# A change to a kernel

A Trainium2 kernel in Tile. Each change is traced through the code before it is run; then its result is given, and at the end why.

## The inputs

The reference program's inputs, by name, type and shape:

~~~text
x: float32 [2, 128, 256, 256]
L0_conv_W_qkv: float32 [384, 128]
L0_conv_W_out: float32 [128, 128]
L0_conv_rel_height: float32 [23, 32]
L0_conv_rel_width: float32 [23, 32]
L1_conv_w1: float32 [128, 128, 5, 1]
L1_conv_w3: float32 [128, 1, 3, 1]
L1_conv_w4: float32 [128, 3, 1, 8]
~~~

## The kernel

This version passes the check below. Parts that the changes do not touch are left out, as marked.

~~~python
from contextlib import ExitStack
import numpy as np
import concourse.bass as bass
import concourse.tile as tile
from concourse import mybir
from concourse._compat import with_exitstack
F32 = mybir.dt.float32
I32 = mybir.dt.int32
AF = mybir.ActivationFunctionType
ALU = mybir.AluOpType
AX = mybir.AxisListType
PSUM = bass.MemoryType.PSUM
DRAM = bass.MemoryType.DRAM
PE = mybir.EngineType.PE
P = 128
W = 256
HEADS = 4
DH = 32
NREL = 23
SCALE = DH ** -0.5
NEG = -1.0e30
NPAIR = 16
XC = 131
XW = 272
DEN_LOW, DEN_HIGH = 1.0e-24, 1.0e36
def host_constants():
    ident = np.eye(P, dtype=np.float32)
    gavg = np.zeros((P, P), np.float32)
    for g in range(P // 4):
        gavg[4 * g : 4 * g + 4, 4 * g : 4 * g + 4] = 0.25
    kb = np.zeros((HEADS, 32, 6, 10), np.float32)
    for c in range(10):
        kb[:, c, :, c] = 1.0
# ... lines 34 to 36 left out
    kb[:, 17, :, :4] = NEG
    flag = np.zeros((2, 4 * NPAIR * 4, 2, 4), np.float32)
    flag[0, :, 0] = 1.0
    flag[1, :, 1] = 1.0
    hot = np.zeros((HEADS, 32, 64), np.float32)
    for key in range(64):
        j, i = divmod(key, 6)
        if key < 60:
            if j < 6:
# ... lines 46 to 48 left out
            hot[:, 12 + i, key] = 1.0
        hot[:, 18, key] = 0.0 if j < 6 else NEG
        hot[:, 19, key] = 0.0 if 4 <= j < 10 else NEG
    keep = np.zeros((HEADS, 32, 2, 2), np.float32)
    for e in range(2):
        keep[:, 6 * e : 6 * e + 6, e, 0] = 1.0
# ... lines 55 to 57 left out
    for ch in range(P):
        sel[:, ch % 8, ch] = 1.0
    return {
        "c_ident": ident,
        "c_sel": sel.reshape(P, P),
        "c_gavg": gavg,
        "c_kb": kb.reshape(P, 60),
        "c_flag": flag.reshape(2, 4 * NPAIR, 32),
        "c_hot": hot.reshape(P, 64),
        "c_keep": keep.reshape(P, 4),
    }
class Norms:
    def __init__(self, nc, glob, small, gavg, ns):
        self.nc, self.glob, self.small, self.gavg, self.ns = nc, glob, small, gavg, ns
    def new(self, name, tag):
        return self.glob.tile([P, self.ns * 4, 6], F32, tag=tag, name=name)
    def chunk(self, st, n, t):
        for c in range(t.shape[1] // 2):
            self.nc.vector.bn_stats(
                st[:, n + c, :], t[:, 2 * c : 2 * c + 2, :].rearrange("p a w -> p (a w)")
            )
    def group(self, st, ps_pool, name):
        nc, glob, small, gavg = self.nc, self.glob, self.small, self.gavg
        mv = small.tile([P, 2], F32, tag="mv", name=f"mv_{name}")
        nc.vector.bn_aggr(mv, st.rearrange("p n k -> p (n k)"))
        pm = ps_pool.tile([P, 512], F32, tag="pj", name=f"pm_{name}")
        nc.tensor.matmul(pm[:, 0:1], gavg, mv[:, 0:1], start=True, stop=True)
        mean = glob.tile([P, 1], F32, tag=f"mean_{name}", name=f"mean_{name}")
        nc.vector.tensor_copy(mean, pm[:, 0:1])
        d = small.tile([P, 1], F32, tag="d", name=f"d_{name}")
        nc.vector.tensor_sub(d, mv[:, 0:1], mean)
        q = small.tile([P, 1], F32, tag="q", name=f"q_{name}")
        nc.vector.tensor_mul(q, d, d)
        nc.vector.tensor_add(q, q, mv[:, 1:2])
        pv = ps_pool.tile([P, 512], F32, tag="pj", name=f"pv_{name}")
        nc.tensor.matmul(pv[:, 0:1], gavg, q, start=True, stop=True)
        v = small.tile([P, 1], F32, tag="v", name=f"v_{name}")
        nc.vector.tensor_scalar(v, pv[:, 0:1], 1e-5, None, ALU.add)
        sd = small.tile([P, 1], F32, tag="sd", name=f"sd_{name}")
        nc.scalar.activation(sd, v, AF.Sqrt)
        r0 = small.tile([P, 1], F32, tag="r0", name=f"r0_{name}")
# ... lines 99 to 102 left out
        rstd = glob.tile([P, 1], F32, tag=f"rstd_{name}", name=f"rstd_{name}")
        nc.vector.reciprocal(rstd, r0)
        return mean, rstd
def attention_fast(tc, io, x1_d, norm, st_x, st_y, tags, ends):
    nc = tc.nc
    x = io["x"]
    NB, _, H, _ = x.shape
    NS = H // 8
    NU = 2 * NB * NS
    with ExitStack() as l0:
        cst = l0.enter_context(tc.tile_pool(name="f_cst", bufs=1))
        ps_pj = l0.enter_context(tc.tile_pool(name="f_pj", bufs=4, space=PSUM))
        ps_s = l0.enter_context(tc.tile_pool(name="f_s", bufs=1, space=PSUM))
        def cload(name, src, shape):
            t = cst.tile(shape, F32, tag=f"f_{name}", name=f"f_{name}")
            nc.sync.dma_start(t, src)
            return t
        wqkvT = cload("wqkvT", io["w_qkvT"], [P, 3 * P])
        woT = cload("woT", io["w_outT"], [P, P])
        hot = cload("hot", io["c_hot"], [P, 64])
        keep = cload("keep", io["c_keep"], [P, 4])
        wq_s = cst.tile([P, P], F32, tag="f_wq_s", name="f_wq_s")
        nc.scalar.mul(wq_s, wqkvT[:, 0:P], SCALE)
        wkT = wqkvT[:, P : 2 * P]
        wvT = wqkvT[:, 2 * P : 3 * P]
        xn = [cst.tile([P, 2, 2, XC, 6], F32, tag=f"f_xn{i}", name=f"f_xn{i}") for i in range(2)]
        kt = [
            [cst.tile([P, 2, XC, 6], F32, tag=f"f_kt{r}{i}", name=f"f_kt{r}{i}") for i in range(2)]
            for r in range(2)
        ]
        vt = cst.tile([P, NPAIR, HEADS, 2, 33], F32, tag="f_vt", name="f_vt")
        sc = [ps_s.tile([P, 512], F32, tag=f"s{h}", name=f"f_s{h}") for h in range(HEADS)]
        xq = cst.tile([P, 4, 4, 4, 2 * NPAIR], F32, tag="f_xq", name="f_xq")
        wb = cst.tile([P, 4, 4, HEADS, 32], F32, tag="f_wb", name="f_wb")
        for i in range(2):
            nc.gpsimd.memset(xn[i], 0.0)
            for r in range(2):
                nc.gpsimd.memset(kt[r][i], 0.0)
        nc.gpsimd.memset(vt, 0.0)
        for c in range(2):
            nc.gpsimd.memset(vt[64 * c : 64 * c + 64, :, :, c, 32:33], 1.0)
        nc.gpsimd.memset(wb, 0.0)
        with ExitStack() as setup:
            sp = setup.enter_context(tc.tile_pool(name="f_setup", bufs=6))
            wq_nat = sp.tile([P, P], F32, tag="wq_nat", name="f_wq_nat", bufs=1)
            nc.sync.dma_start(wq_nat, io["w_q"])
            relT = sp.tile([P, 2 * NREL], F32, tag="relT", name="f_relT", bufs=1)
            nc.sync.dma_start(relT, io["relT"])
            g_rel = sp.tile([P, HEADS, 2 * NREL], F32, tag="g_rel", name="f_g_rel", bufs=1)
            for h in range(HEADS):
                pg = ps_pj.tile([P, 512], F32, tag="pj", name=f"f_pg_{h}")
                nc.tensor.matmul(
                    pg[:, : 2 * NREL], wq_nat[32 * h : 32 * h + 32, :],
                    relT[32 * h : 32 * h + 32, :], start=True, stop=True,
                )
                nc.scalar.mul(g_rel[:, h, :], pg[:, : 2 * NREL], SCALE)
            for t in range(4):
                o = 11 - 2 * t
                nc.scalar.copy(wb[:, t, 0, :, 0:6], g_rel[:, :, o : o + 11 : 2])
                nc.scalar.copy(wb[:, t, 0, :, 6:12], g_rel[:, :, o : o + 11 : 2])
                for t1 in range(1, 4):
                    nc.scalar.copy(wb[:, t, t1, :, 0:12], wb[:, t, 0, :, 0:12])
                o = NREL + 11 - 2 * t
                for t2 in range(4):
                    nc.scalar.copy(wb[:, t2, t, :, 12:18], g_rel[:, :, o : o + 11 : 2])
            for s in range(NS):
                t = sp.tile([P, 8, W], F32, tag="sx", name=f"f_sx_0_{s}")
                nc.sync.dma_start(t, x[0, :, 8 * s : 8 * s + 8, :])
                norm.chunk(st_x[0], 4 * s, t)
        rawp = l0.enter_context(tc.tile_pool(name="f_raw", bufs=4))
        x1p = l0.enter_context(tc.tile_pool(name="f_x1", bufs=2))
        wk = l0.enter_context(tc.tile_pool(name="f_wk", bufs=2))
        raws, norms, qs, cfs, pts, ots, rcs = ({} for _ in range(7))
        def stats_chunk(b, c):
            t = rawp.tile([P, 4, W], F32, tag="sx", name=f"f_sx_{b}_{c}", bufs=2)
            nc.sync.dma_start(t, x[b, :, 4 * c : 4 * c + 4, :])
            norm.chunk(st_x[b], 2 * c, t)
        def load_rows(k):
            b, s = divmod(k, NS)
            t = rawp.tile([P, 10, W], F32, tag="raw", name=f"f_raw_{k}")
            n = min(10, H - 8 * s)
            nc.sync.dma_start(t[:, 0:n, :], x[b, :, 8 * s : 8 * s + n, :])
            raws[k] = t
        def normalise(k):
            b, s = divmod(k, NS)
            if s == 0:
                norms[b] = norm.group(st_x[b], ps_pj, f"x{b}")
                st_y[b] = norm.new(f"st_y{b}", tags[(2 * b + 2) % 3])
                if b + 1 < NB:
                    st_x[b + 1] = norm.new(f"st_x{b + 1}", tags[(2 * b + 1) % 3])
            mean, rstd = norms[b]
            cur, prev = xn[k % 2], xn[(k + 1) % 2]
            cells = cur.rearrange("p r c j i -> p (r c) j i")
            if s == 0:
                nc.gpsimd.memset(cells[:, :, :, 0:1], 0.0)
                lo = 0
            else:
                nc.gpsimd.tensor_copy(
                    cells[:, :, :, 0:2], prev.rearrange("p r c j i -> p (r c) j i")[:, :, :, 4:6]
                )
                lo = 1
            hi = min(10, H - 8 * s) // 2
            rows = raws[k].rearrange("p (i r) (j c) -> p c r j i", r=2, c=2)
            for c in range(2):
                nc.vector.tensor_scalar(
                    cur[:, :, c, 1:129, 1 + lo : 1 + hi], rows[:, c, :, :, lo:hi], mean, rstd,
                    ALU.subtract, ALU.mult,
                )
            if hi < 5:
                nc.gpsimd.memset(cells[:, :, :, 1 + hi : 6], 0.0)
            by_place = cells[:, :, 1:129, 1:5].rearrange("p a (m b) i -> p b i a m", b=4)
            for t2 in range(4):
                nc.gpsimd.tensor_copy(xq[:, t2], by_place[:, t2])
        def keys(u):
            k, r = divmod(u, 2)
            s = k % NS
            cur, prev, xt = kt[r][k % 2], kt[r][(k + 1) % 2], xn[k % 2]
            def part(c, lo, hi):
                n = hi - lo
                pk = ps_pj.tile([P, 512], F32, tag="pj", name=f"f_pk_{u}_{c}_{lo}")
                nc.tensor.matmul(
                    pk[:, : n * P], wkT, xt[:, r, c, 1:129, lo:hi], start=True, stop=True
                )
                nc.scalar.copy(
                    cur[:, c, 1:129, lo:hi], pk[:, : n * P].rearrange("p (j i) -> p j i", i=n)
                )
            if s > 0:
                nc.gpsimd.tensor_copy(cur[:, :, :, 0:2], prev[:, :, :, 4:6])
            parts = [(c, 0, 2) for c in range(2)] if s == 0 else []
            return [lambda p=p: part(*p) for p in parts + [(c, 2, 6) for c in range(2)]]
        def queries(u):
            k, r = divmod(u, 2)
            q = wk.tile([P, 2, 512], F32, tag="q", name=f"f_q_{u}")
            qs[u] = q
            def part(c):
                pq = ps_pj.tile([P, 512], F32, tag="pj", name=f"f_pq_{u}_{c}")
                nc.tensor.matmul(
                    pq, wq_s, xn[k % 2][:, r, c, 1:129, 1:5], start=True, stop=True
                )
                nc.scalar.copy(q[:, c, :], pq)
            return [lambda c=c: part(c) for c in range(2)]
        def coefficients(k, t2):
            if t2 == 0:
                cfs[k] = wk.tile([P, 4, NPAIR, 2, 4, 4], F32, tag="cf", name=f"f_cf_{k}")
            cf = cfs[k].rearrange("p a n e b t -> p e b t (a n)")
            bank = []
            def part(t1):
                if t1 == 0:
                    bank.append(ps_pj.tile([P, 512], F32, tag="pj", name=f"f_pa_{k}_{t2}"))
                pa = bank[0]
                nc.tensor.matmul(
                    pa[:, P * t1 : P * t1 + P], wb[:, t2, t1].rearrange("p h x -> p (h x)"),
                    xq[:, t2, t1].rearrange("p a m -> p (a m)"), start=True, stop=True,
                )
                if t1 == 3:
                    by_e = pa.rearrange("p (t m e) -> p e t m", t=4, e=2)
                    nc.scalar.activation(
                        cf[:, 0, t2], by_e[:, 0], AF.Identity, bias=keep[:, 1:2], scale=keep[:, 0:1]
                    )
                    nc.vector.tensor_scalar(
                        cf[:, 1, t2], by_e[:, 1], keep[:, 2:3], keep[:, 3:4], ALU.mult, ALU.add
                    )
            return [lambda t=t: part(t) for t in range(4)]
        def values(u, j):
            k, r = divmod(u, 2)
            xt = xn[k % 2].rearrange("p r c j i -> p r c (j i)")
            bank = []
            def part(n):
                if n == 0:
                    bank.append(ps_pj.tile([P, 512], F32, tag="pj", name=f"f_pv_{u}_{j}"))
                pv = bank[0]
                for c in range(2):
                    o = 48 * (4 * j + n)
                    nc.tensor.matmul(
                        pv[64 * c : 64 * c + 64, P * n : P * n + P], xt[:, r, c, o : o + 64], wvT,
                        start=True, stop=True,
                    )
                if n == 3:
                    for c in range(2):
                        rows = slice(64 * c, 64 * c + 64)
                        (nc.vector.tensor_copy if c else nc.scalar.copy)(
                            vt[rows, 4 * j : 4 * j + 4, :, c, 0:32],
                            pv[rows].rearrange("p (n h d) -> p n h d", n=4, h=HEADS),
                        )
            return [lambda n=n: part(n) for n in range(4)]
        def biases(u):
            k, r = divmod(u, 2)
            for h in range(HEADS):
                rows = slice(32 * h, 32 * h + 32)
                for c in range(2):
                    nc.tensor.matmul(
                        sc[h][64 * c : 64 * c + 64, :], hot[rows, :],
                        cfs[k].rearrange("p a n e b t -> p a (n e b t)")[rows, 2 * r + c],
                        start=True, stop=False, skip_group_check=True,
                    )
        def scores(u, half):
            k, r = divmod(u, 2)
            keys_k = kt[r][k % 2].rearrange("p c j i -> p c (j i)")
            for n in range(8 * half, 8 * half + 8):
                for h in range(HEADS):
                    rows = slice(32 * h, 32 * h + 32)
                    for c in range(2):
                        nc.tensor.matmul(
                            sc[h][64 * c : 64 * c + 64, 32 * n : 32 * n + 32],
                            keys_k[rows, c, 48 * n : 48 * n + 64], qs[u][rows, c, 32 * n : 32 * n + 32],
                            start=False, stop=n == NPAIR - 1, skip_group_check=True,
                        )
            if half:
                pts[u] = wk.tile([P, HEADS, 512], F32, tag="p", name=f"f_p_{u}", bufs=1)
                for h in range(HEADS):
                    nc.scalar.activation(pts[u][:, h], sc[h], AF.Exp)
        def attend(u):
            p = pts.pop(u)
            on = wk.tile([P, 2, NPAIR, 32], F32, tag="on", name=f"f_on_{u}", bufs=1)
            k, r = divmod(u, 2)
            if r == 0:
                rcs[0] = wk.tile([P, 2, NPAIR, 2, 1], F32, tag="rc", name=f"f_rc_{k}")
            for lo, hi in ((0, 6), (6, 11), (11, NPAIR)):
                bank = ps_pj.tile([P, 512], F32, tag="pj", name=f"f_o_{u}_{lo}")
                po = bank[:, 0 : 66 * (hi - lo)].rearrange("p (n c d) -> p n c d", c=2, d=33)
                for n in range(lo, hi):
                    for h in range(HEADS):
                        nc.tensor.matmul(
                            po[32 * h : 32 * h + 32, n - lo], p[:, h, 32 * n : 32 * n + 32],
                            vt[:, n, h], start=True, stop=True,
                        )
                rc = rcs[0][:, r, lo:hi]
                nc.vector.reciprocal(rc, po[:, :, :, 32:33])
                nc.vector.tensor_tensor(
                    on[:, :, lo:hi].rearrange("p c n d -> p n c d"), po[:, :, :, 0:32],
                    rc.to_broadcast([P, hi - lo, 2, 32]), ALU.mult,
                )
            for c in range(2):
                ot = wk.tile([P, 512], F32, tag=f"ot{c}", name=f"f_ot_{u}_{c}", bufs=1)
                nc.vector.transpose(ot, on[:, c].rearrange("p n d -> p (n d)"))
                ots[u, c] = ot
            if r == 1:
                flat = rcs[0].rearrange("p a b c d -> p (a b c d)")
                ok = wk.tile([P, 4 * NPAIR], F32, tag="ok", name=f"f_ok_{k}")
                nc.vector.tensor_scalar(ok, flat, 1.0 / DEN_HIGH, None, ALU.is_ge)
                nc.vector.scalar_tensor_tensor(ok, flat, 1.0 / DEN_LOW, ok, ALU.is_le, ALU.mult)
                nc.vector.tensor_reduce(ends[:, k : k + 1], ok, AX.X, ALU.min)
        def project(u):
            k, r = divmod(u, 2)
            b, s = divmod(k, NS)
            x1 = x1p.tile([P, 4, W], F32, tag="x1", name=f"f_x1_{u}")
            for c in range(2):
                py = ps_pj.tile([P, 512], F32, tag="pj", name=f"f_py_{u}_{c}")
                nc.tensor.matmul(py, woT, ots.pop((u, c)), start=True, stop=True)
                nc.vector.tensor_tensor(
                    x1[:, :, c:W:2], py.rearrange("p (m t) -> p t m", t=4), raws[k][:, r:8:2, c:W:2],
                    ALU.add,
                )
            nc.gpsimd.dma_start(x1_d[b][s][:, r:8:2, :], x1)
            norm.chunk(st_y[b], 4 * s + 2 * r, x1)
            if r == 1:
                del raws[k]
        def emit(parts):
            for f in parts:
                f()
        load_rows(0)
        load_rows(1)
        with tc.manual_schedule(engines={PE}):
            normalise(0)
            emit(keys(0) + queries(0))
            for t2 in range(4):
                emit(coefficients(0, t2))
            for u in range(NU + 1):
                k, r = divmod(u, 2)
                b, s = divmod(k, NS)
                if u == NU:
                    project(u - 1)
                    break
                more = k + 1 < NB * NS
                if r == 0:
                    if k + 2 < NB * NS:
                        load_rows(k + 2)
                    if more:
                        normalise(k + 1)
                if b + 1 < NB and s + 1 < NS:
                    stats_chunk(b + 1, 2 * s + r)
                    if u < 2:
                        stats_chunk(b + 1, 2 * NS - 2 + u)
                biases(u)
                scores(u, 0)
                for j in range(4):
                    emit(values(u, j))
                scores(u, 1)
                if u + 1 < NU:
                    emit(keys(u + 1))
                if u > 0:
                    project(u - 1)
                attend(u)
                if more:
                    emit(coefficients(k + 1, 2 * r) + coefficients(k + 1, 2 * r + 1))
                if u + 1 < NU:
                    emit(queries(u + 1))
                del qs[u]
def convolutions_fast(tc, io, x1_d, norm, st_y, out):
    nc = tc.nc
    NB, _, H, _ = io["x"].shape
    NS = H // 8
    with ExitStack() as l1:
        cst = l1.enter_context(tc.tile_pool(name="f_l1c", bufs=1))
        rawp = l1.enter_context(tc.tile_pool(name="f_raw1", bufs=4))
        tp = l1.enter_context(tc.tile_pool(name="f_t1", bufs=2))
        wk = l1.enter_context(tc.tile_pool(name="f_wk1", bufs=2))
        ps_pj = l1.enter_context(tc.tile_pool(name="f_ps_pj1", bufs=1, space=PSUM))
        ps_a = l1.enter_context(tc.tile_pool(name="f_ps_a", bufs=2, space=PSUM))
        ps_g = l1.enter_context(tc.tile_pool(name="f_ps_g", bufs=1, space=PSUM))
        ps_b = l1.enter_context(tc.tile_pool(name="f_ps_b", bufs=1, space=PSUM))
        w1 = cst.tile([P, 5, P], F32, tag="w1", name="w1")
        nc.sync.dma_start(w1, io["w1T"])
        w3 = cst.tile([P, 3], F32, tag="w3", name="w3")
        nc.sync.dma_start(w3, io["w3"])
        w4 = cst.tile([P, 3, 32], F32, tag="w4", name="w4")
        nc.sync.dma_start(w4, io["w4g"])
        sel = cst.tile([P, P], F32, tag="sel", name="sel")
        nc.sync.dma_start(sel, io["c_sel"])
        xn = [cst.tile([P, 12, 260], F32, tag=f"xm{i}", name=f"xm{i}") for i in range(2)]
        for i in range(2):
            nc.gpsimd.memset(xn[i], 0.0)
        raws = {}
        def load_rows1(b, s):
            if s == 0:
                pre = rawp.tile([P, 8, W], F32, tag="raw", name=f"raw1_{b}_pre")
                nc.sync.dma_start(pre[:, 5:8, :], x1_d[b][0][:, 0:3, :])
                raws[b, -1] = pre
            t = rawp.tile([P, 8, W], F32, tag="raw", name=f"raw1_{b}_{s}")
            nc.sync.dma_start(t[:, 0:5, :], x1_d[b][s][:, 3:8, :])
            if s + 1 < NS:
                nc.sync.dma_start(t[:, 5:8, :], x1_d[b][s + 1][:, 0:3, :])
            raws[b, s] = t
        def normalise1(b, s, k, mean, rstd):
            cur, prev = xn[k % 2], xn[(k + 1) % 2]
            if s == 0:
                nc.gpsimd.memset(cur[:, 0:1, :], 0.0)
                nc.vector.tensor_scalar(
                    cur[:, 1:4, 2 : 2 + W], raws[b, -1][:, 5:8, :], mean, rstd, ALU.subtract, ALU.mult
                )
            else:
                nc.gpsimd.tensor_copy(cur[:, 0:4, :], prev[:, 8:12, :])
            n = 8 if s + 1 < NS else 5
            nc.vector.tensor_scalar(
                cur[:, 4 : 4 + n, 2 : 2 + W], raws[b, s][:, 0:n, :], mean, rstd, ALU.subtract, ALU.mult
# ... lines 448 to 452 left out
        def start_strip(k):
            b, s = divmod(k, NS)
            if s == 0:
                norms[b] = norm.group(st_y[b], ps_pj, f"y{b}")
            load_rows1(b, s)
            normalise1(b, s, k, *norms[b])
        start_strip(0)
        for k in range(NB * NS):
            b, s = divmod(k, NS)
            xt = xn[k % 2]
            t1 = tp.tile([P, 10, W], F32, tag="t1", name=f"t1_{k}")
            if s == 0:
                nc.gpsimd.memset(t1[:, 0:1, :], 0.0)
                pa = ps_a.tile([P, 512], F32, tag="a", name=f"a_{k}_first")
                for tap in (2, 3, 4):
                    nc.tensor.matmul(
                        pa[:, 0:W], w1[:, tap, :], xt[:, tap - 1, 2 : 2 + W],
                        start=tap == 2, stop=tap == 4,
                    )
                nc.scalar.copy(t1[:, 1, :], pa[:, 0:W])
            else:
                nc.gpsimd.tensor_copy(t1[:, 0:2, :], t1s[k - 1][:, 8:10, :])
            t1s[k] = t1
            if s + 1 == NS:
                nc.gpsimd.memset(t1[:, 9:10, :], 0.0)
            for j in (2, 4, 6, 8):
                n = 1 if j == 8 and s + 1 == NS else 2
                pa = ps_a.tile([P, 512], F32, tag="a", name=f"a_{k}_{j}")
                for tap in range(5):
                    nc.tensor.matmul(
                        pa[:, : n * W], w1[:, tap, :], xt[:, j - 2 + tap : j - 2 + tap + n, 2 : 2 + W],
                        start=tap == 0, stop=tap == 4,
                    )
                nc.scalar.copy(t1[:, j : j + n, :].rearrange("p r w -> p (r w)"), pa[:, : n * W])
            pg = ps_g.tile([P, 512], F32, tag="g", name=f"g_{k}")
            for tap in range(3):
                for j in range(4):
                    nc.tensor.matmul(
                        pg[32 * j : 32 * j + 32, :], w4[:, tap, :],
                        xt[:, 2 * j + 1 : 2 * j + 3, 2 * tap : 2 * tap + W],
                        start=tap == 0, stop=tap == 2,
                    )
            t4 = wk.tile([P, 512], F32, tag="t4", name=f"t4_{k}")
            nc.scalar.copy(t4, pg)
            t3 = wk.tile([P, 8, W], F32, tag="t3", name=f"t3_{k}")
            nc.scalar.activation(t3, t1[:, 0:8, :], AF.Copy, scale=w3[:, 0:1])
# ... lines 499 to 502 left out
            y = wk.tile([P, 8, W], F32, tag="y", name=f"y_{k}")
            for j in range(4):
                pb = ps_b.tile([P, 512], F32, tag=f"b{j}", name=f"b_{k}_{j}")
                nc.tensor.matmul(
                    pb, sel[32 * j : 32 * j + 32, :], t4[32 * j : 32 * j + 32, :], start=True, stop=True
                )
                nc.vector.tensor_tensor(
# ... lines 510 to 515 left out
            del raws[b, s - 1]
            if k + 1 < NB * NS:
                start_strip(k + 1)
def kernel_body(tc, io, out):
    nc = tc.nc
    NB, _, H, _ = io["x"].shape
    NS = H // 8
    with ExitStack() as ctx:
        glob = ctx.enter_context(tc.tile_pool(name="f_glob", bufs=1))
        dram = ctx.enter_context(tc.tile_pool(name="f_dram", bufs=1, space=DRAM))
        small = ctx.enter_context(tc.tile_pool(name="f_small", bufs=4))
        gavg = glob.tile([P, P], F32, tag="f_gavg", name="f_gavg")
        nc.sync.dma_start(gavg, io["c_gavg"])
        x1_d = [
            [dram.tile([P, 8, W], F32, tag=f"f_x1_{b}_{s}", name=f"f_x1_{b}_{s}") for s in range(NS)]
            for b in range(NB)
        ]
        norm = Norms(nc, glob, small, gavg, NS)
        tags = ("f_st0", "f_st1", "f_st2")
        st_x, st_y = {0: norm.new("f_st_x0", tags[0])}, {}
        ends = glob.tile([P, NB * NS], F32, tag="f_ends", name="f_ends")
        attention_fast(tc, io, x1_d, norm, st_x, st_y, tags, ends)
        good = in_range(tc, glob, ends)
        convolutions_fast(tc, io, x1_d, norm, st_y, out)
        count = nc.values_load(good, min_val=0, max_val=P)
    with tc.If(count < P):
        tile_halo_attention_then_conv(tc, io, out)
def in_range(tc, glob, ends):
    nc = tc.nc
    with ExitStack() as ctx:
        sp = ctx.enter_context(tc.tile_pool(name="f_range", bufs=1))
        ps = ctx.enter_context(tc.tile_pool(name="f_range_ps", bufs=1, space=PSUM))
        both = sp.tile([P, 1], F32, tag="both", name="both")
        nc.vector.tensor_reduce(both, ends, AX.X, ALU.min)
        ones = sp.tile([P, 1], F32, tag="ones", name="ones")
        nc.vector.memset(ones, 1.0)
        total = ps.tile([P, 512], F32, tag="total", name="total")
        nc.tensor.matmul(total[0:1, 0:1], both, ones, start=True, stop=True)
        good = glob.tile([1, 1], I32, tag="good", name="good")
        nc.vector.tensor_copy(good, total[0:1, 0:1])
    return good
@with_exitstack
def tile_halo_attention_then_conv(ctx: ExitStack, tc: tile.TileContext, io, out):
    nc = tc.nc
    x = io["x"]
    NB, _, H, _ = x.shape
    NS = H // 8
    glob = ctx.enter_context(tc.tile_pool(name="glob", bufs=1))
    dram = ctx.enter_context(tc.tile_pool(name="dram", bufs=1, space=DRAM))
    small = ctx.enter_context(tc.tile_pool(name="small", bufs=4))
    def load(name, src, shape):
        t = glob.tile(shape, F32, tag=name, name=name)
        nc.sync.dma_start(t, src)
        return t
    ident = load("ident", io["c_ident"], [P, P])
    gavg = load("gavg", io["c_gavg"], [P, P])
    x1_d = [
        [dram.tile([P, 8, W], F32, tag=f"x1_{b}_{s}", name=f"x1_{b}_{s}") for s in range(NS)]
        for b in range(NB)
    ]
    def new_stats(name, tag):
        return glob.tile([P, NS * 4, 6], F32, tag=tag, name=name)
    def chunk_stats(st, n, t):
        for c in range(t.shape[1] // 2):
            nc.vector.bn_stats(st[:, n + c, :], t[:, 2 * c : 2 * c + 2, :].rearrange("p a w -> p (a w)"))
    def group_norm(st, ps_pool, name):
        mv = small.tile([P, 2], F32, tag="mv", name=f"mv_{name}")
        nc.vector.bn_aggr(mv, st.rearrange("p n k -> p (n k)"))
        pm = ps_pool.tile([P, 512], F32, tag="pj", name=f"pm_{name}")
        nc.tensor.matmul(pm[:, 0:1], gavg, mv[:, 0:1], start=True, stop=True)
        mean = glob.tile([P, 1], F32, tag=f"mean_{name}", name=f"mean_{name}")
        nc.vector.tensor_copy(mean, pm[:, 0:1])
        d = small.tile([P, 1], F32, tag="d", name=f"d_{name}")
        nc.vector.tensor_sub(d, mv[:, 0:1], mean)
        q = small.tile([P, 1], F32, tag="q", name=f"q_{name}")
        nc.vector.tensor_mul(q, d, d)
        nc.vector.tensor_add(q, q, mv[:, 1:2])
        pv = ps_pool.tile([P, 512], F32, tag="pj", name=f"pv_{name}")
        nc.tensor.matmul(pv[:, 0:1], gavg, q, start=True, stop=True)
        v = small.tile([P, 1], F32, tag="v", name=f"v_{name}")
        nc.vector.tensor_scalar(v, pv[:, 0:1], 1e-5, None, ALU.add)
        sd = small.tile([P, 1], F32, tag="sd", name=f"sd_{name}")
        nc.scalar.activation(sd, v, AF.Sqrt)
        r0 = small.tile([P, 1], F32, tag="r0", name=f"r0_{name}")
# ... lines 600 to 603 left out
        rstd = glob.tile([P, 1], F32, tag=f"rstd_{name}", name=f"rstd_{name}")
        nc.vector.reciprocal(rstd, r0)
        return mean, rstd
    st_x, st_y = {0: new_stats("st_x0", "st0")}, {}
    with ExitStack() as l0:
        cst = l0.enter_context(tc.tile_pool(name="l0c", bufs=1))
        ps_pj = l0.enter_context(tc.tile_pool(name="ps_pj", bufs=3, space=PSUM))
        ps_s = l0.enter_context(tc.tile_pool(name="ps_s", bufs=2, space=PSUM))
        ps_t = l0.enter_context(tc.tile_pool(name="ps_t", bufs=1, space=PSUM))
        ps_o = l0.enter_context(tc.tile_pool(name="ps_o", bufs=1, space=PSUM))
        def cload(name, src, shape):
            t = cst.tile(shape, F32, tag=name, name=name)
            nc.sync.dma_start(t, src)
            return t
        wqkvT = cload("wqkvT", io["w_qkvT"], [P, 3 * P])
        woT = cload("woT", io["w_outT"], [P, P])
        kb = cload("kb", io["c_kb"], [P, 60])
        wq_s = cst.tile([P, P], F32, tag="wq_s", name="wq_s")
        nc.scalar.mul(wq_s, wqkvT[:, 0:P], SCALE)
        wkT = wqkvT[:, P : 2 * P]
        wvT = wqkvT[:, 2 * P : 3 * P]
        wb = cst.tile([P, 4, 8, HEADS, 32], F32, tag="wb", name="wb")
        xn = [cst.tile([P, 12, XW], F32, tag=f"xn{i}", name=f"xn{i}") for i in range(2)]
        kt = [cst.tile([P, 4, 6, 130], F32, tag=f"kt{i}", name=f"kt{i}") for i in range(2)]
        qbd = [cst.tile([P, NPAIR, HEADS, 4, 8], F32, tag=f"qbd{i}", name=f"qbd{i}") for i in range(2)]
        abd = cst.tile([P, 4, NPAIR, HEADS, 4, 8], F32, tag="abd", name="abd")
        xu = [cst.tile([P, NPAIR, 6, 10], F32, tag=f"xu{i}", name=f"xu{i}") for i in range(2)]
        pt = [cst.tile([P, 8, 64], F32, tag=f"pt{i}", name=f"pt{i}") for i in range(3)]
        vt = [cst.tile([P, 4, HEADS, 33], F32, tag=f"vt{i}", name=f"vt{i}") for i in range(3)]
# ... lines 633 to 644 left out
        setup = ctx.enter_context(ExitStack())
        sp = setup.enter_context(tc.tile_pool(name="setup", bufs=1))
        wq_nat = sp.tile([P, P], F32, tag="wq_nat", name="wq_nat")
        nc.sync.dma_start(wq_nat, io["w_q"])
        relT = sp.tile([P, 2 * NREL], F32, tag="relT", name="relT")
        nc.sync.dma_start(relT, io["relT"])
        g_rel = sp.tile([P, HEADS, 2 * NREL], F32, tag="g_rel", name="g_rel")
        for h in range(HEADS):
            pg = ps_pj.tile([P, 512], F32, tag="pj", name=f"pg_{h}")
# ... lines 654 to 668 left out
        for s in range(NS):
            t = sp.tile([P, 8, W], F32, tag="sx", name=f"sx_0_{s}", bufs=6)
# ... lines 671 to 673 left out
        rawp = l0.enter_context(tc.tile_pool(name="raw", bufs=3))
        x1p = l0.enter_context(tc.tile_pool(name="x1", bufs=3))
        wk = l0.enter_context(tc.tile_pool(name="wk", bufs=2))
        def stats_chunk(b, c):
            t = rawp.tile([P, 4, W], F32, tag="sx", name=f"sx_{b}_{c}", bufs=2)
            nc.sync.dma_start(t, x[b, :, 4 * c : 4 * c + 4, :])
            chunk_stats(st_x[b], 2 * c, t)
        raws = {}
        def load_rows(b, s):
            if s == 0:
                pre = rawp.tile([P, 2, W], F32, tag="pre", name=f"raw_{b}_pre", bufs=1)
                nc.sync.dma_start(pre, x[b, :, 0:2, :])
                raws[b, -1] = pre
            t = rawp.tile([P, 8, W], F32, tag="raw", name=f"raw_{b}_{s}")
            n = min(8, H - 8 * s - 2)
            nc.sync.dma_start(t[:, 0:n, :], x[b, :, 8 * s + 2 : 8 * s + 2 + n, :])
            raws[b, s] = t
        def normalise(b, s, k, mean, rstd):
            cur, prev = xn[k % 2], xn[(k + 1) % 2]
            if s == 0:
                nc.gpsimd.memset(cur[:, 0:2, :], 0.0)
                nc.vector.tensor_scalar(
                    cur[:, 2:4, 2 : 2 + W], raws[b, -1], mean, rstd, ALU.subtract, ALU.mult
                )
            else:
                nc.gpsimd.tensor_copy(cur[:, 0:4, 0:260], prev[:, 8:12, 0:260])
            n = min(8, H - 8 * s - 2)
            nc.vector.tensor_scalar(
                cur[:, 4 : 4 + n, 2 : 2 + W], raws[b, s][:, 0:n, :], mean, rstd, ALU.subtract, ALU.mult
            )
            if n < 8:
                nc.gpsimd.memset(cur[:, 4 + n : 12, :], 0.0)
        def keys(b, s, k):
            cur, prev = kt[k % 2], kt[(k + 1) % 2]
            xt = xn[k % 2]
            if s > 0:
                nc.gpsimd.tensor_copy(cur[:, :, 0:2, :], prev[:, :, 4:6, :])
            for ab in range(4):
                r, c = ab // 2, ab % 2
                for lo, hi in ((0, 2), (2, 6)) if s == 0 else ((2, 6),):
                    n = hi - lo
                    pk = ps_pj.tile([P, 512], F32, tag="pj", name=f"pk_{k}_{ab}_{lo}")
                    nc.tensor.matmul(
                        pk[:, : n * P], wkT, xt[:, 2 * lo + r : 2 * hi : 2, 2 + c : 2 + W : 2],
                        start=True, stop=True,
                    )
                    nc.scalar.copy(
                        cur[:, ab, lo:hi, 1:129], pk[:, : n * P].rearrange("p (r c) -> p r c", c=P)
                    )
        def unfold(k, ab):
            r, c = ab // 2, ab % 2
            xv = xn[k % 2].rearrange("p r (k c) -> p k r c", c=16)
            nc.gpsimd.tensor_copy(xu[ab % 2][:, :, :, 0:8], xv[:, 0:NPAIR, r : r + 11 : 2, c : c + 15 : 2])
            nc.gpsimd.tensor_copy(xu[ab % 2][:, :, :, 8:10], xv[:, 1 : NPAIR + 1, r : r + 11 : 2, c : c + 3 : 2])
        def biases(k):
            xv = xn[k % 2].rearrange("p r (k c) -> p r c k", c=16)
            for t1 in range(4):
                pa = ps_pj.tile([P, 512], F32, tag="pj", name=f"pa_{k}_{t1}")
                for v in range(8):
                    col = 2 + 8 * (v // 4) + 2 * (v % 4)
                    c, k0 = col % 16, col // 16
                    nc.tensor.matmul(
                        pa[:, 64 * v : 64 * v + 64],
                        wb[:, t1, v].rearrange("p h r -> p (h r)"),
                        xv[:, 2 + 2 * t1 : 4 + 2 * t1, c : c + 2, k0 : k0 + NPAIR],
                        start=True, stop=True,
                    )
                for h in range(HEADS):
                    nc.scalar.copy(
                        abd[32 * h : 32 * h + 16, :, :, h, t1, :].rearrange("p k n v -> p (k n) v"),
                        pa[32 * h : 32 * h + 16, :].rearrange("p (v m) -> p m v", v=8),
                    )
        def queries(k, ab):
            r, c = ab // 2, ab % 2
            pq = ps_pj.tile([P, 512], F32, tag="pj", name=f"pq_{k}_{ab}")
            nc.tensor.matmul(
                pq, wq_s, xn[k % 2][:, 2 + r : 10 : 2, 2 + c : 2 + W : 2], start=True, stop=True
            )
            for h in range(HEADS):
                nc.scalar.copy(
                    qbd[ab % 2][32 * h : 32 * h + 32, :, h].rearrange("p n t v -> p t n v"),
                    pq[32 * h : 32 * h + 32, :].rearrange("p (t n v) -> p t n v", t=4, v=8),
                )
        def values(i):
            k, g = divmod(i, 8)
            ab, half = divmod(g, 2)
            pv = ps_pj.tile([P, 512], F32, tag="pj", name=f"pv_{i}")
            for j in range(8):
                r0 = 64 * (j % 2)
                nc.tensor.matmul(
                    pv[r0 : r0 + 60, P * (j // 2) : P * (j // 2) + P],
                    xu[ab % 2][:, 8 * half + j].rearrange("p r c -> p (r c)"), wvT, start=True, stop=True,
                )
            for r0 in (0, 64):
                (nc.vector.tensor_copy if r0 else nc.scalar.copy)(
                    vt[i % 3][r0 : r0 + 60, :, :, 0:32],
                    pv[r0 : r0 + 60, :].rearrange("p (j h d) -> p j h d", j=4, h=HEADS),
                )
        def scores(i):
            k, g = divmod(i, 8)
            ab, half = divmod(g, 2)
            ps = ps_s.tile([P, 8, 64], F32, tag="s", name=f"s_{i}")
            for j in range(8):
                c0 = 8 * (8 * half + j)
                dst = ps[:, j, 0:60]
                nc.tensor.matmul(
                    dst, qbd[ab % 2][:, 8 * half + j].rearrange("p h t v -> p (h t v)"),
                    kt[k % 2][:, ab, :, c0 : c0 + 10], start=True, stop=False,
                )
                nc.tensor.matmul(
                    dst, abd[:, ab, 8 * half + j].rearrange("p h t v -> p (h t v)"), kb,
                    start=False, stop=True,
                )
            mx = wk.tile([P, 8, 1], F32, tag="mx", name=f"mx_{i}")
            nc.vector.tensor_reduce(mx, ps[:, :, 0:60], AX.X, ALU.max)
            p = pt[i % 3]
            nc.vector.tensor_tensor(p[:, :, 0:60], ps[:, :, 0:60], mx.to_broadcast([P, 8, 60]), ALU.subtract)
            nc.scalar.activation(p[:, :, 0:60], p[:, :, 0:60], AF.Exp)
        pts = {}
        def transposes(i):
            p = pt[i % 3]
            pp = ps_t.tile([P, 4, P], F32, tag="t", name=f"t_{i}")
            for j in range(4):
                nc.tensor.transpose(pp[:, j, :], p[:, 2 * j : 2 * j + 2, :].rearrange("p a b -> p (a b)"), ident)
            t = wk.tile([P, 4, P], F32, tag="ptT", name=f"ptT_{i}")
            if i % 2:
                nc.scalar.copy(t, pp)
            else:
                nc.vector.tensor_copy(t, pp)
            pts[i] = t
        po = {}
        def attend(i):
            half = i % 2
            if half == 0:
                for par in range(2):
                    po[par] = ps_o.tile([P, 8, 33], F32, tag=f"o{par}", name=f"o_{i}_{par}")
            t = pts.pop(i)
            v = vt[i % 3]
            for j in range(4):
                for par in range(2):
                    r0 = 64 * par
                    for h in range(HEADS):
                        nc.tensor.matmul(
                            po[par][32 * h : 32 * h + 32, 4 * half + j, :],
                            t[r0 : r0 + 60, j, 32 * h : 32 * h + 32],
                            v[r0 : r0 + 60, j, h, :],
                            start=True, stop=True,
                        )
        ots = {}
        def head_outputs(i):
            on = wk.tile([P, 8, 2, 32], F32, tag="on", name=f"on_{i}", bufs=1)
            for par in range(2):
                rc = wk.tile([P, 8, 1], F32, tag="rc", name=f"rc_{i}_{par}")
                nc.vector.reciprocal(rc, po[par][:, :, 32:33])
                nc.vector.tensor_tensor(
                    on[:, :, par, :], po[par][:, :, 0:32], rc.to_broadcast([P, 8, 32]), ALU.mult
                )
            ot = wk.tile([P, 512], F32, tag="ot", name=f"ot_{i}")
            nc.vector.transpose(ot, on.rearrange("p a b d -> p (a b d)"))
            ots[i] = ot
        x1s = {}
        def project(i, b, s):
            k, g = divmod(i, 8)
            ab = g // 2
            r, c = ab // 2, ab % 2
            if c == 0:
                x1s[0] = x1p.tile([P, 4, W], F32, tag="x1", name=f"x1_{k}_{r}")
            x1 = x1s[0]
            ot = ots.pop(i)
            py = ps_pj.tile([P, 512], F32, tag="pj", name=f"py_{i}")
            nc.tensor.matmul(
                py, woT, ot.rearrange("p (n t q) -> p t n q", n=NPAIR, t=4), start=True, stop=True
            )
            pr = py.rearrange("p (t c) -> p t c", t=4)
            above = raws[b, s - 1] if s == 0 else raws[b, s - 1][:, 6:8, :]
            nc.vector.tensor_tensor(x1[:, 0, c:W:2], pr[:, 0, :], above[:, r, c:W:2], ALU.add)
            nc.vector.tensor_tensor(
                x1[:, 1:4, c:W:2], pr[:, 1:4, :], raws[b, s][:, r:6:2, c:W:2], ALU.add
            )
            if c == 1:
                nc.gpsimd.dma_start(x1_d[b][s][:, r:8:2, :], x1)
                chunk_stats(st_y[b], 4 * s + 2 * r, x1)
            if ab == 3:
                del raws[b, s - 1]
        norms = {}
        def prepare(k):
            b, s = divmod(k, NS)
            if s == 0:
                norms[b] = group_norm(st_x[b], ps_pj, f"x{b}")
                st_y[b] = new_stats(f"st_y{b}", f"st{(2 * b + 2) % 3}")
                if b + 1 < NB:
                    st_x[b + 1] = new_stats(f"st_x{b + 1}", f"st{(2 * b + 1) % 3}")
            normalise(b, s, k, *norms[b])
            keys(b, s, k)
# ... lines 868 to 898 left out
    with ExitStack() as l1:
        cst = l1.enter_context(tc.tile_pool(name="l1c", bufs=1))
        rawp = l1.enter_context(tc.tile_pool(name="raw1", bufs=4))
        tp = l1.enter_context(tc.tile_pool(name="t1", bufs=2))
        wk = l1.enter_context(tc.tile_pool(name="wk1", bufs=2))
        ps_pj = l1.enter_context(tc.tile_pool(name="ps_pj1", bufs=1, space=PSUM))
        ps_a = l1.enter_context(tc.tile_pool(name="ps_a", bufs=3, space=PSUM))
        ps_b = l1.enter_context(tc.tile_pool(name="ps_b", bufs=3, space=PSUM))
        w1 = cst.tile([P, 5, P], F32, tag="w1", name="w1")
        nc.sync.dma_start(w1, io["w1T"])
        w3 = cst.tile([P, 3], F32, tag="w3", name="w3")
        nc.sync.dma_start(w3, io["w3"])
        w4 = cst.tile([P, 3, P], F32, tag="w4", name="w4")
        nc.sync.dma_start(w4, io["w4"])
        xn = [cst.tile([P, 12, 260], F32, tag=f"xm{i}", name=f"xm{i}") for i in range(2)]
# ... lines 914 to 916 left out
        def load_rows1(b, s):
            if s == 0:
                pre = rawp.tile([P, 8, W], F32, tag="raw", name=f"raw1_{b}_pre")
                nc.sync.dma_start(pre[:, 5:8, :], x1_d[b][0][:, 0:3, :])
                raws[b, -1] = pre
            t = rawp.tile([P, 8, W], F32, tag="raw", name=f"raw1_{b}_{s}")
            nc.sync.dma_start(t[:, 0:5, :], x1_d[b][s][:, 3:8, :])
            if s + 1 < NS:
                nc.sync.dma_start(t[:, 5:8, :], x1_d[b][s + 1][:, 0:3, :])
            raws[b, s] = t
# ... lines 927 to 943 left out
        def start_strip(k):
            b, s = divmod(k, NS)
            if s == 0:
                norms[b] = group_norm(st_y[b], ps_pj, f"y{b}")
            load_rows1(b, s)
            normalise1(b, s, k, *norms[b])
        start_strip(0)
        for k in range(NB * NS):
            b, s = divmod(k, NS)
            xt = xn[k % 2]
            t1 = tp.tile([P, 10, W], F32, tag="t1", name=f"t1_{k}")
            if s == 0:
                nc.gpsimd.memset(t1[:, 0:1, :], 0.0)
                pa = ps_a.tile([P, 512], F32, tag="a", name=f"a_{k}_first")
# ... lines 958 to 968 left out
            for j in (2, 4, 6, 8):
                n = 1 if j == 8 and s + 1 == NS else 2
                pa = ps_a.tile([P, 512], F32, tag="a", name=f"a_{k}_{j}")
# ... lines 972 to 977 left out
            t3 = wk.tile([P, 8, W], F32, tag="t3", name=f"t3_{k}")
# ... lines 979 to 983 left out
            y = wk.tile([P, 8, W], F32, tag="y", name=f"y_{k}")
            for j in range(0, 8, 2):
                pb = ps_b.tile([P, 512], F32, tag="b", name=f"b_{k}_{j}")
# ... lines 987 to 1001 left out
def lay_out(inputs):
# ... lines 1003 to 1008 left out
    return {
# ... lines 1010 to 1013 left out
        "relT": c(np.tile(rel, (HEADS, 1))),
        "w1T": c(np.asarray(inputs["L1_conv_w1"])[:, :, :, 0].transpose(1, 2, 0)),
        "w3": c(np.asarray(inputs["L1_conv_w3"])[:, 0, :, 0]),
        "w4": c(np.tile(w4, (1, 1, P // w4.shape[-1]))),
# ... lines 1018 to 1020 left out
def kernel(**inputs):
# ... lines 1022 to 1025 left out
    io = {
        n: nc.dram_tensor(f"in_{n}", a.shape, mybir.dt.from_np(a.dtype), kind="ExternalInput").ap()
        for n, a in arrays.items()
    }
    out = nc.dram_tensor("out", arrays["x"].shape, F32, kind="ExternalOutput").ap()
# ... lines 1031 to 1035 left out
~~~

## The check

Each version is built for the chip and then run in the instruction-level simulator with its race detector on. The run must end, and the outputs must be finite and agree with the reference within bounds. A version can fail by a data race, a semaphore race, a deadlock, NaN or inf, wrong values, a read of memory that it has not written, or a refusal by the build. The simulator fills memory that was never written with NaN and refuses most reads of bytes that still belong to an earlier tile. Tile gives a tile its slot at its first write; tiles of one tag take their slots in the order in which the code first writes them, while other ready work may be reordered; a deadlock over slots is found when the kernel is built. The race detector takes semaphore waits and drains, with what follows from them, as order. Queue order serves between TensorE's matmuls and transposes, except in the row-tile case below; on another engine it does not order a compute instruction's write after an earlier compute instruction's read, whatever the distance. It also counts as data races, when nothing orders them, two engines on one PSUM bank and 32-partition quadrant, reads included; two matmuls from different row tiles of one tiling mode into one bank and quadrant; and two Pool instructions in which different Q7 cores both read or both write the same 16 partitions, the cores being counted from each operand's start partition. A wait on an engine's compute instruction covers its earlier compute instructions. Most reads of SBUF or PSUM bytes last written under another tensor's name are refused, padding included.

## Change 1, to the kernel above

~~~diff
--- before.py
+++ after.py
@@ -103,7 +103,7 @@
         rstd = glob.tile([P, 1], F32, tag=f"rstd_{name}", name=f"rstd_{name}")
         nc.vector.reciprocal(rstd, r0)
         return mean, rstd
-def attention_fast(tc, io, x1_d, norm, st_x, st_y, tags, ends):
+def attention_fast(tc, io, x1_d, norm, st_x, st_y, tags, ends, dram):
     nc = tc.nc
     x = io["x"]
     NB, _, H, _ = x.shape
@@ -130,7 +130,13 @@
             [cst.tile([P, 2, XC, 6], F32, tag=f"f_kt{r}{i}", name=f"f_kt{r}{i}") for i in range(2)]
             for r in range(2)
         ]
-        vt = cst.tile([P, NPAIR, HEADS, 2, 33], F32, tag="f_vt", name="f_vt")
+        vt = cst.tile([P, NPAIR, 2, HEADS, 33], F32, tag="f_vt", name="f_vt")
+        vx = [cst.tile([P, 2, 4, HEADS, 33], F32, tag=f"f_vx{i}", name=f"f_vx{i}") for i in range(2)]
+        vx0 = cst.tile([P, 2, 2, HEADS, 33], F32, tag="f_vx0", name="f_vx0")
+        v_d = [
+            [dram.tile([2, XC, 6, HEADS * 33], F32, tag=f"f_v{r}{i}", name=f"f_v{r}{i}") for i in range(2)]
+            for r in range(2)
+        ]
         sc = [ps_s.tile([P, 512], F32, tag=f"s{h}", name=f"f_s{h}") for h in range(HEADS)]
         xq = cst.tile([P, 4, 4, 4, 2 * NPAIR], F32, tag="f_xq", name="f_xq")
         wb = cst.tile([P, 4, 4, HEADS, 32], F32, tag="f_wb", name="f_wb")
@@ -139,10 +145,21 @@
             for r in range(2):
                 nc.gpsimd.memset(kt[r][i], 0.0)
         nc.gpsimd.memset(vt, 0.0)
-        for c in range(2):
-            nc.gpsimd.memset(vt[64 * c : 64 * c + 64, :, :, c, 32:33], 1.0)
+        for i in range(2):
+            nc.gpsimd.memset(vx[i], 1.0)
+        nc.gpsimd.memset(vx0, 1.0)
         nc.gpsimd.memset(wb, 0.0)
         with ExitStack() as setup:
+            pad = setup.enter_context(tc.tile_pool(name="f_pad", bufs=1)).tile(
+                [6, HEADS, 33], F32, tag="f_pad", name="f_pad"
+            )
+            nc.gpsimd.memset(pad, 0.0)
+            nc.gpsimd.memset(pad[:, :, 32:33], 1.0)
+            for r in range(2):
+                for i in range(2):
+                    for c in range(2):
+                        for j in (0, XC - 2, XC - 1):
+                            nc.sync.dma_start(v_d[r][i][c, j], pad.rearrange("p h d -> p (h d)"))
             sp = setup.enter_context(tc.tile_pool(name="f_setup", bufs=6))
             wq_nat = sp.tile([P, P], F32, tag="wq_nat", name="f_wq_nat", bufs=1)
             nc.sync.dma_start(wq_nat, io["w_q"])
@@ -169,7 +186,7 @@
                 t = sp.tile([P, 8, W], F32, tag="sx", name=f"f_sx_0_{s}")
                 nc.sync.dma_start(t, x[0, :, 8 * s : 8 * s + 8, :])
                 norm.chunk(st_x[0], 4 * s, t)
-        rawp = l0.enter_context(tc.tile_pool(name="f_raw", bufs=4))
+        rawp = l0.enter_context(tc.tile_pool(name="f_raw", bufs=3))
         x1p = l0.enter_context(tc.tile_pool(name="f_x1", bufs=2))
         wk = l0.enter_context(tc.tile_pool(name="f_wk", bufs=2))
         raws, norms, qs, cfs, pts, ots, rcs = ({} for _ in range(7))
@@ -263,28 +280,43 @@
                         cf[:, 1, t2], by_e[:, 1], keep[:, 2:3], keep[:, 3:4], ALU.mult, ALU.add
                     )
             return [lambda t=t: part(t) for t in range(4)]
-        def values(u, j):
+        def values(u):
             k, r = divmod(u, 2)
-            xt = xn[k % 2].rearrange("p r c j i -> p r c (j i)")
-            bank = []
-            def part(n):
-                if n == 0:
-                    bank.append(ps_pj.tile([P, 512], F32, tag="pj", name=f"f_pv_{u}_{j}"))
-                pv = bank[0]
+            s = k % NS
+            parts = [(0, vx0)] if s == 0 else []
+            for lo, t in parts + [(2, vx[u % 2])]:
+                n = 4 if lo else 2
+                banks = [ps_pj.tile([P, 512], F32, tag="pj", name=f"f_pv_{u}_{lo}_{c}") for c in range(2)]
                 for c in range(2):
-                    o = 48 * (4 * j + n)
-                    nc.tensor.matmul(
-                        pv[64 * c : 64 * c + 64, P * n : P * n + P], xt[:, r, c, o : o + 64], wvT,
-                        start=True, stop=True,
-                    )
-                if n == 3:
-                    for c in range(2):
-                        rows = slice(64 * c, 64 * c + 64)
-                        (nc.vector.tensor_copy if c else nc.scalar.copy)(
-                            vt[rows, 4 * j : 4 * j + 4, :, c, 0:32],
-                            pv[rows].rearrange("p (n h d) -> p n h d", n=4, h=HEADS),
+                    for i in range(n):
+                        nc.tensor.matmul(
+                            banks[c][:, P * i : P * i + P], xn[k % 2][:, r, c, 1:129, lo + i], wvT,
+                            start=True, stop=True,
                         )
-            return [lambda n=n: part(n) for n in range(4)]
+                    (nc.scalar.copy if c else nc.vector.tensor_copy)(
+                        t[:, c, :, :, 0:32],
+                        banks[c][:, : n * P].rearrange("p (i h d) -> p i h d", i=n, h=HEADS),
+                    )
+                nc.sync.dma_start(
+                    v_d[r][k % 2][:, 1:129, lo : lo + n].rearrange("c j i x -> j c (i x)"),
+                    t.rearrange("p c i h d -> p c (i h d)"),
+                )
+            if s + 1 < NS:
+                nc.sync.dma_start(
+                    v_d[r][(k + 1) % 2][:, 1:129, 0:2].rearrange("c j i x -> j c (i x)"),
+                    vx[u % 2][:, :, 2:4].rearrange("p c i h d -> p c (i h d)"),
+                )
+        def gather(u):
+            k, r = divmod(u, 2)
+            for c in range(2):
+                flat = v_d[r][k % 2][c].rearrange("j i x -> (j i) x")
+                src = bass.AP(
+                    tensor=flat.tensor, offset=flat.offset,
+                    ap=[[HEADS * 33, 64], [48 * HEADS * 33, NPAIR], [1, HEADS * 33]],
+                )
+                nc.sync.dma_start(
+                    vt[64 * c : 64 * c + 64, :, c].rearrange("p n h d -> p n (h d)"), src
+                )
         def biases(u):
             k, r = divmod(u, 2)
             for h in range(HEADS):
@@ -324,7 +356,7 @@
                     for h in range(HEADS):
                         nc.tensor.matmul(
                             po[32 * h : 32 * h + 32, n - lo], p[:, h, 32 * n : 32 * n + 32],
-                            vt[:, n, h], start=True, stop=True,
+                            vt[:, n, :, h], start=True, stop=True,
                         )
                 rc = rcs[0][:, r, lo:hi]
                 nc.vector.reciprocal(rc, po[:, :, :, 32:33])
@@ -365,6 +397,8 @@
         with tc.manual_schedule(engines={PE}):
             normalise(0)
             emit(keys(0) + queries(0))
+            values(0)
+            gather(0)
             for t2 in range(4):
                 emit(coefficients(0, t2))
             for u in range(NU + 1):
@@ -374,25 +408,26 @@
                     project(u - 1)
                     break
                 more = k + 1 < NB * NS
-                if r == 0:
-                    if k + 2 < NB * NS:
-                        load_rows(k + 2)
-                    if more:
-                        normalise(k + 1)
+                if r == 0 and more:
+                    normalise(k + 1)
+                if r == 1 and k + 2 < NB * NS:
+                    load_rows(k + 2)
                 if b + 1 < NB and s + 1 < NS:
                     stats_chunk(b + 1, 2 * s + r)
                     if u < 2:
                         stats_chunk(b + 1, 2 * NS - 2 + u)
                 biases(u)
                 scores(u, 0)
-                for j in range(4):
-                    emit(values(u, j))
+                if u + 1 < NU:
+                    values(u + 1)
                 scores(u, 1)
                 if u + 1 < NU:
                     emit(keys(u + 1))
                 if u > 0:
                     project(u - 1)
                 attend(u)
+                if u + 1 < NU:
+                    gather(u + 1)
                 if more:
                     emit(coefficients(k + 1, 2 * r) + coefficients(k + 1, 2 * r + 1))
                 if u + 1 < NU:
@@ -534,7 +569,7 @@
         tags = ("f_st0", "f_st1", "f_st2")
         st_x, st_y = {0: norm.new("f_st_x0", tags[0])}, {}
         ends = glob.tile([P, NB * NS], F32, tag="f_ends", name="f_ends")
-        attention_fast(tc, io, x1_d, norm, st_x, st_y, tags, ends)
+        attention_fast(tc, io, x1_d, norm, st_x, st_y, tags, ends, dram)
         good = in_range(tc, glob, ends)
         convolutions_fast(tc, io, x1_d, norm, st_y, out)
         count = nc.values_load(good, min_val=0, max_val=P)
~~~

### Trace

1. Hunks in order.
- Signature and call: `dram` is passed in.
- `vt` becomes [P,16,2,4,33]. New tiles: `vx[0..1]` [P,2,4,4,33], `vx0` [P,2,2,4,33], DRAM `v_d[r][i]` [2,131,6,132].
- The ones memset on `vt` is removed. `vx` and `vx0` are set to 1.0. The `pad` tile [6,4,33] is stored into `v_d` cells 0, 129, 130.
- `f_raw` goes from 4 to 3 bufs.
- `values(u)` is rewritten, with two "pj" banks per part and stores to `v_d`. `gather(u)` loads `vt` through a hand-built DRAM pattern.
- `attend` reads `vt[:, n, :, h]`.
- Schedule: `values(0)` and `gather(0)` come first, `load_rows` moves to r == 1, `values(u+1)` sits between the score halves, `gather(u+1)` follows `attend(u)`.

2. Does SBUF still fit? Per partition, `vt` is unchanged at 16·2·4·33·4 = 16896 B. `vx` adds 2·4224 = 8448 and `vx0` 2112, together 10560, or 10592 if `vx0` pads to 2176 less alignment slack. One "raw" slot of 10·256·4 = 10240 B is freed. Net growth is under 0.5 KiB. Sum after the change:
- cst: 1536+512+256+16+512 = 2832; xn 2·12576 = 25152; kt 4·6288 = 25152; vt 16896; vx 10560; xq 8192; wb 8192. Total 96976.
- raw 30720, sx 8192, x1 8192: 47104.
- wk: q 8192, cf 16384, p 8192, on 4096, rc 512, ot 4096, ok 512: 41984.
- glob: gavg 512, three stats tiles of NS·96 B (9216 at NS = 32), small tiles under 2 KiB.
The total is about 197,800 B, against about 212,992 usable by the Trainium skill, page SBUF — State Buffer. The setup phase holds 96976 + 49152 + about 2 KiB + glob, which is smaller.

3. Do three "raw" slots suffice? `load_rows(0)` and `load_rows(1)` take two. u = 1 loads raw 2 into the third. u = 3 (k = 1) loads raw 3 and needs raw 0 free. Its last reader is `project(1)`, written in u = 2, earlier in program order. In general, u = 2k+1 loads k+2 and needs k−1, last read by `project(2k−1)` in u = 2k. `normalise(k+1)` at u = 2k reads raw k+1, loaded at u = 2k−1. The load may hold the sync queue until `project(2k−1)` ends. That project needs `attend(2k−1)`, hence `gather(2k−1)`, written at u = 2k−2, before the load. The wait chain points backwards only, so no cycle forms.

4. PSUM "pj" has 4 slots. For s == 0, `values` makes four banks; each is written, then copied out directly after its matmuls, and no bank is held across the function. `banks[0]` is read by VectorE only, `banks[1]` by ScalarE only, and two live tiles sit in different banks. The matmuls use all 128 rows, so only one row tile is involved. Each has `start=True, stop=True` into disjoint columns 128·i; a later start clears bits, not data, and nothing accumulates. The copy reads `: n * P` columns, 256 or 512, all written.

5. Is the stationary operand legal? `xn[k % 2][:, r, c, 1:129, lo + i]` is [128,128] with a column step of 6 elements. The output partition is j−1. One free dimension with an element step along the partition is what an operand encodes. The moving operand `wvT` is 128 columns. In `attend`, `vt[:, n, :, h]` is [P,2,33] with step 132, as 66 columns in order (c, d), matching `po` "n c d". The old operand had the same order, contiguous; a two-dimensional moving operand with steps is expressible.

6. Is `xn` ready and intact? `values(u+1)` at even u = 2k reads `xn[k%2]` with r = 1. `normalise(k+1)` writes the other buffer. At odd u it reads `xn[(k+1)%2]`, written by `normalise(k+1)` at u = 2k. `normalise(k+2)` overwrites `xn[k%2]` at u = 2k+2, after all those reads.

7. Who writes `v_d[r][k%2]` before `gather`? Cells 0, 129, 130, all six rows, both c: the pad stores, shape [6,132] on both sides. Cells 1..128, rows 2..5: `values` with lo = 2. Rows 0..1: the `vx0` part when s == 0, otherwise the carry of strip k−1, `vx[:, :, 2:4]` (rows 4, 5) under `s + 1 < NS`. This mirrors `cells[..., 0:2] = prev[..., 4:6]`. At the last strip of a batch no carry is written and the next strip has s == 0. The rearranges group adjacent dimensions: (i x) spans 528 elements and (i h d) equals 4·132 = 528; the carry gives 264 on both sides.

8. Carry ordering: `values(u+1)` for (k', r) writes rows 0..1 of `v_d[r][(k'+1)%2]`. That buffer was last read by the gather of (k'−1, r), written earlier. Its next read is the gather of (k'+1, r), later. With u = 1: `values(2)` is k = 1, r = 0; it writes rows 2..5 of `v_d[0][1]` and the carry into `v_d[0][0]`, which `gather(0)` has read. `gather(2)` reads `v_d[0][1]`, whose rows 0..1 came from `values(0)`. `vx[u%2]` is rewritten two steps later, after its stores.

9. Gather bounds and values: row = p + 48n, p < 64, n < 16, largest 783 of 786 rows per c. Rows 774..785 are pad cells. The old code took `xt[:, r, c, 48n : 48n+64]`, the same flat (j i) rows. Halo cells of `xn` were zero, giving v = 0 with a one in column 32; `pad` holds exactly that. For s == 0 row 0 of `xn` is zeroed, so v = 0, and column 32 stays 1.0 from the memset because copies touch `0:32` only. The destination `vt[64c:64c+64, :, c]` leaves the off-diagonal blocks at 0 from the memset, column 32 included, as before.

10. Is the hand-built source tracked? `bass.AP(tensor=flat.tensor, offset=flat.offset, ...)` names the same tile tensor. The Trainium skill, page DMA: Bandwidth & Descriptors, states that one queue does not order a DMA after an earlier one's write, so a semaphore wait is needed, and that a source may repeat elements, which the overlapping windows do. The order comes from Tile's access history on that tensor, which `tensor=flat.tensor` preserves. The partition-step warnings concern SBUF-side patterns; this one is DRAM-side. Descriptors: 1024 runs of 528 B, far under the limit.

11. `vt` reuse: `gather(u+1)` overwrites `vt` after `attend(u)` reads it on TensorE, and `attend(u+1)` reads it afterwards; Tile places both waits, all pointing backwards.

12. Pool neighbours: the two `pad` memsets cover partitions 0..5 from start 0, so core 0 does both. The `vx` memsets start at partition 0 on separate tiles. The removed memset from partition 64 carried no wait that another reader needs. `pad` is read by DMA after a Tile wait, and its release follows those stores.

13. No fault was followed to a failure. The riskiest access is the gather's read of `v_d` through the hand-built pattern, closed by `tensor=flat.tensor, offset=flat.offset` and by the full coverage in step 7. Second is the strided stationary operand, a possible refusal. The forecast is a pass.

Verdict before the run: it passes the check (chance of passing: 73 in 100).

### Result

The version deadlocked.

~~~text
DeadlockException: Deadlock detected!
Tile f_vx0_159 (needed by I-179, InstMemset from kernel.py::150) is waiting for a slot of tag 'f_vx0' (without tag= or offset=, a tile's tag is its name) of pool 'f_cst' (bufs=1); all of that tag's slots are held by f_vx0_157.
Tile f_raw_3_1449 (needed by I-1450, InstDMACopy from kernel.py::201) is waiting for a slot of tag 'raw' of pool 'f_raw' (bufs=3); all of that tag's slots are held by f_raw_0_470, f_raw_1_472, f_raw_2_876.
Tile f_pv_1_2_0_678 (needed by I-680, InstMatmult from kernel.py::292) is waiting for a slot of tag 'pj' of pool 'f_pj' (bufs=4); all of that tag's slots are held by f_pv_0_0_0_528, f_pv_0_0_1_529, f_pv_1_0_0_669, f_pv_1_0_1_670.
If the tiles on a line above must be live at the same time, raise bufs= for their tag or give some of them another tag.
  line 1066, in kernel: with tile.TileContext(nc) as tc:
~~~

## Trying a fix

The first line says that `f_vx0_159`, needed by the memset I-179, waits for the one slot of tag `f_vx0` in `f_cst`, held by `f_vx0_157`. Change 1's list `vx` forms its tags with `f"f_vx{i}"`, so `vx[0]` has tag `f_vx0`; the next line gives the separate tile `vx0` that tag again. `vx[0]` is written first and keeps the slot through its use by later `values` calls, so `memset(vx0, 1.0)` cannot start. `values(0)` and `values(1)` cannot copy their `lo == 0` banks into `vx0`: those are the four banks holding `pj`, and the `raw` line follows from the same halt. Both tiles live together, so the repair must supply a second slot. A distinct tag does that at `vx0`'s own size; a second buffer would reserve the larger size. No other printed tag collides.

~~~diff
--- before.py
+++ after.py
@@ -133,5 +133,5 @@
         vt = cst.tile([P, NPAIR, 2, HEADS, 33], F32, tag="f_vt", name="f_vt")
         vx = [cst.tile([P, 2, 4, HEADS, 33], F32, tag=f"f_vx{i}", name=f"f_vx{i}") for i in range(2)]
-        vx0 = cst.tile([P, 2, 2, HEADS, 33], F32, tag="f_vx0", name="f_vx0")
+        vx0 = cst.tile([P, 2, 2, HEADS, 33], F32, tag="f_vtop", name="f_vtop")
         v_d = [
             [dram.tile([2, XC, 6, HEADS * 33], F32, tag=f"f_v{r}{i}", name=f"f_v{r}{i}") for i in range(2)]
~~~

With its own tag the tile gets its slot at its memset, the four `pj` banks can be copied out, and the later projections can free `raw`. The new slot adds 2112 bytes per partition, which the trace's total already counts separately and which fits. What remains is what the deadlock hid: the dependency tracking of the hand-built gather source and the strided operands. Both look sound from the code, so a pass is likelier than not. Chance of passing: 80 in 100.

The patched version passed the check.

The run confirms that a tag of its own for `vx0` ends all three waits, and that the gather source and strided operands pass the simulator; the patched version was not run on a chip. The patch cures the fault and adds no order. It gives up 2112 bytes per partition, already in the change's budget, and no part of the change. Renaming the tags of the `vx` list would serve as well.

## Why change 1 failed

Slots go by tag, not by Python variable: where a tag has one slot, as in `f_cst` with `bufs=1`, a second tile of the tag gets it only when the first is released, after the first's last use. The message states the slot count and the allocator enforces it when the kernel is built. Before the change each tile of `f_cst` had its own tag, so all could stay live for the whole of `attention_fast`.

On a chip. The build stops while the instructions are being ordered, so no program exists and nothing reaches a chip.

The trace in hindsight. No step expanded the new tags. Step 1 listed the new tiles by variable and shape, "`vx[0..1]` [P,2,4,4,33], `vx0` [P,2,2,4,33]", without them. Step 2 gave each a slot, "`vx` adds 2·4224 = 8448 and `vx0` 2112, together 10560". With the shared tag the figure is 8448, and the cst total 94864 rather than 96976; its "10592" follows from nothing. Step 12 said the memsets fall "on separate tiles" and took separate slots for granted. Writing `f"f_vx{i}"` out for i = 0 beside `tag="f_vx0"` on the following line would have shown the clash.

Step 4's "no bank is held across the function" is false in the failing version, where the copies into `vx0` never start. Step 3's slot count is right, and its "no cycle" holds for the patched version. The risks ranked in step 13, the hand-built gather and the strided stationary operand, both stand in the patched version, which passed.

To carry over. When a change adds tiles to a pool, expand every formatted tag for each index and compare it with the other tags in that pool. If more tiles of one tag must be live together than the tag has slots, two with `bufs=1`, the build deadlocks.
